# Rescheduling of the tail of the gated block: the first four output tiles finish on ScalarE and GpSimd, with mix, gate/up, pair-forming and transpose steps moved earlier

A Trainium2 kernel in raw Bass, reviewed for correctness before it was run.

## The reference

~~~python
import numpy as np
import jax
import jax.numpy as jnp
def _softmax(x, axis=-1):
    return jax.nn.softmax(x, axis=axis)
def _gelu(x):
    return jax.nn.gelu(x, approximate=True)
def _silu(x):
    return jax.nn.silu(x)
def _sigmoid(x):
    return jax.nn.sigmoid(x)
def _layernorm(x, axis=-1, eps=1e-05):
    m = jnp.mean(x, axis=axis, keepdims=True)
    v = jnp.var(x, axis=axis, keepdims=True)
    return (x - m) / jnp.sqrt(v + eps)
def _scatter_add(tgt, idx, src, axis=0):
    return tgt.at[idx].add(src)
def _segment_sum(src, seg, n):
    return jax.ops.segment_sum(src, seg, n)
kernel_name = 'mk_flamingo_gated_d1_seqx_r8_bae4a1'
def setup_inputs(seed: int=0):
    np.random.seed(seed)
    _w = jnp.asarray
    def _rec_inputs():
        import jax
        import jax.numpy as jnp
        _rk = jax.random.key(seed)
        x = 0.0003765 + 1 * jax.random.normal(jax.random.fold_in(_rk, 1), (8, 128, 256), jnp.float32)
        _lenS = 128 - jax.random.randint(jax.random.fold_in(_rk, 7), (8,), 0, max(1, 128 // 4) + 1, jnp.int32)
        _lenS2 = 128 - jax.random.randint(jax.random.fold_in(_rk, 8), (8,), 0, max(1, 128 // 4) + 1, jnp.int32)
        _ctx_2048P = jax.random.normal(jax.random.fold_in(_rk, 11), (8, 16, 256), jnp.float32)
        _ctx_2048c = jax.random.dirichlet(jax.random.fold_in(_rk, 511), 0.3 * jnp.ones((16,), jnp.float32), (8, 128))
        _ctx_2048t = jnp.einsum('bsk,bkd->bsd', _ctx_2048c, _ctx_2048P)
        _ctx_2048t = _ctx_2048t * jax.lax.rsqrt(jnp.mean(jnp.square(_ctx_2048t)) + 1e-12) * 0.953939
        ctx_2048 = -0.000292821 + 1.00034 * (_ctx_2048t + 0.3 * jax.random.normal(jax.random.fold_in(_rk, 611), (8, 128, 256), jnp.float32))
        _g = jax.random.normal(jax.random.fold_in(_rk, 9001), (2, 1), jnp.float32)
        _g = jnp.sign(_g) * jnp.maximum(jnp.abs(_g), 1.0) + (_g == 0) * 1.0
        g_xattn = _g[0]
        g_ffn = _g[1]
        return (x, ctx_2048, g_xattn, g_ffn)
    x, ctx_2048, g_xattn, g_ffn = _rec_inputs()
    def _L0_xattn_setup():
        import jax, jax.numpy as jnp
        import numpy as np
        key = jax.random.key(seed)
        k1, k2, k3, k4, k5 = jax.random.split(key, 5)
        B, D_MODEL, L = (2, 128, 256)
        HEAD_DIM = 8
        H = D_MODEL // HEAD_DIM
        return {'k': jax.random.normal(k1, (B, D_MODEL, L), dtype=jnp.float32), 'v': jax.random.normal(k2, (B, D_MODEL, L), dtype=jnp.float32), 'q': jax.random.normal(k3, (B, D_MODEL, L), dtype=jnp.float32), 'ssm_kernel': jax.random.normal(k4, (H, L), dtype=jnp.float32), 'D': jax.random.normal(k5, (H,), dtype=jnp.float32), 'head_dim': HEAD_DIM}
    _L0_xattn_all = _L0_xattn_setup()
    _L0_xattn_in = {k: v for k, v in _L0_xattn_all.items() if k in ('ssm_kernel', 'D')}
    del _L0_xattn_all
    def _L0_ffn_setup():
        import jax, jax.numpy as jnp
        import numpy as np
        EPS = 1e-05
        def _quant_weight(w):
            scale = jnp.mean(jnp.abs(w)) + EPS
            wq = jnp.clip(jnp.round(w / scale), -1.0, 1.0) * scale
            return w + jax.lax.stop_gradient(wq - w)
        def _quant_act(x):
            scale = jnp.maximum(jnp.max(jnp.abs(x), axis=-1, keepdims=True), EPS) / 127.0
            xq = jnp.clip(jnp.round(x / scale), -128.0, 127.0) * scale
            return x + jax.lax.stop_gradient(xq - x)
        def bitlinear(x, w):
            return jnp.einsum('bsi,oi->bso', _quant_act(x), _quant_weight(w))
        key = jax.random.key(seed)
        k1, k2, k3, k4 = jax.random.split(key, 4)
        d_model, d_ff = (256, 1024)
        B, S = (4, 256)
        x = jax.random.normal(k1, (B, S, d_model), dtype=jnp.float32)
        w_gate = jax.random.normal(k2, (d_ff, d_model), dtype=jnp.float32) * 0.02
        w_up = jax.random.normal(k3, (d_ff, d_model), dtype=jnp.float32) * 0.02
        w_down = jax.random.normal(k4, (d_model, d_ff), dtype=jnp.float32) * 0.02
        return {'x': x, 'w_gate': w_gate, 'w_up': w_up, 'w_down': w_down}
    _L0_ffn_all = _L0_ffn_setup()
    _L0_ffn_in = {k: v for k, v in _L0_ffn_all.items() if k in ('w_gate', 'w_up', 'w_down')}
    del _L0_ffn_all
    return {'x': x, 'ctx_2048': ctx_2048, 'g_xattn': g_xattn, 'g_ffn': g_ffn, 'L0_xattn_ssm_kernel': _L0_xattn_in['ssm_kernel'], 'L0_xattn_D': _L0_xattn_in['D'], 'L0_ffn_w_gate': _L0_ffn_in['w_gate'], 'L0_ffn_w_up': _L0_ffn_in['w_up'], 'L0_ffn_w_down': _L0_ffn_in['w_down']}
def reference(x, ctx_2048, g_xattn, g_ffn, L0_xattn_ssm_kernel, L0_xattn_D, L0_ffn_w_gate, L0_ffn_w_up, L0_ffn_w_down):
    import jax
    import jax.numpy as jnp
    def _L0_xattn_ref(k, v, q, ssm_kernel, D, head_dim):
        import jax, jax.numpy as jnp
        import numpy as np
        B, HD, L = k.shape
        H = HD // head_dim
        fft_size = 2 * L
        k_ = k.reshape(B, H, head_dim, L)
        v_ = v.reshape(B, H, head_dim, L)
        q_ = q.reshape(B, H, head_dim, L)
        kv = jnp.einsum('bhil,bhjl->bijhl', k_, v_)
        kv_f = jnp.fft.rfft(kv, n=fft_size)
        kernel_f = jnp.fft.rfft(ssm_kernel, n=fft_size)
        y = jnp.fft.irfft(kv_f * kernel_f, n=fft_size)[..., :L]
        out = y + kv * D[None, None, None, :, None]
        out = jnp.einsum('bijhl,bhil->bjhl', out, q_)
        out = jnp.transpose(out, (0, 2, 1, 3)).reshape(B, H * head_dim, L)
        return out.astype(k.dtype)
    def _L0_ffn_ref(x, w_gate, w_up, w_down):
        import jax, jax.numpy as jnp
        import numpy as np
        EPS = 1e-05
        def _quant_weight(w):
            scale = jnp.mean(jnp.abs(w)) + EPS
            wq = jnp.clip(jnp.round(w / scale), -1.0, 1.0) * scale
            return w + jax.lax.stop_gradient(wq - w)
        def _quant_act(x):
            scale = jnp.maximum(jnp.max(jnp.abs(x), axis=-1, keepdims=True), EPS) / 127.0
            xq = jnp.clip(jnp.round(x / scale), -128.0, 127.0) * scale
            return x + jax.lax.stop_gradient(xq - x)
        def bitlinear(x, w):
            return jnp.einsum('bsi,oi->bso', _quant_act(x), _quant_weight(w))
        gate = jax.nn.sigmoid(bitlinear(x, w_gate))
        up = bitlinear(x, w_up)
        h = gate * up
        return bitlinear(h, w_down)
    x = x + jnp.tanh(g_xattn[0]) * _L0_xattn_ref(ctx_2048, ctx_2048, _layernorm(x, axis=-1), L0_xattn_ssm_kernel, L0_xattn_D, 8)
    x = x + jnp.tanh(g_ffn[0]) * _L0_ffn_ref(_layernorm(x, axis=-1), L0_ffn_w_gate, L0_ffn_w_up, L0_ffn_w_down)
    return x
_drawn_inputs = setup_inputs
def setup_inputs(seed=0):
    import zlib
    import numpy as np
    out = dict(_drawn_inputs(seed))
    spreads = {}
    factors = {'L0_ffn_w_gate': 8.0, 'L0_ffn_w_up': 8.0, 'L0_ffn_w_down': 8.0}
    for name, (base, spread) in spreads.items():
        noise = np.random.default_rng([zlib.crc32(name.encode()), seed]).standard_normal(out[name].shape)
        drawn = base * np.exp(spread * noise) if base else spread * noise
        out[name] = jnp.asarray(drawn.astype(out[name].dtype))
    for name, factor in factors.items():
        out[name] = (out[name] * factor).astype(out[name].dtype)
    return out
~~~

## The kernel before

This version passed the check below.

~~~python
from contextlib import ExitStack
import concourse.bass as bass
from concourse import mybir
ALU = mybir.AluOpType
ACT = mybir.ActivationFunctionType
F32 = mybir.dt.float32
BF16 = mybir.dt.bfloat16
AX_X = mybir.AxisListType.X
LN_EPS = 1e-5
Q_EPS = 1e-5
ROUND = 12582912.0
P = 128
HD = 8
HB = HD // 2
PAIRS = 3 * HB * HB
GH = 4
def gated_block(nc, x, ctx_in, g_xattn, g_ffn, filt, D, w_gate, w_up, w_down, out):
    B, S, L = x.shape
    H = filt.shape[0]
    F = w_gate.shape[0]
    NH = 2
    BH = B // NH
    NP = B // 2
    LB = L // P
    KT = L // P
    FT = F // P
    NG = H // GH
    ROWS = LB * BH
    SLOTS = HD
    ACC = SLOTS // 4
    FW = 512
    NF = F // FW
    assert S == P and L == 2 * P and B == 8 and H * HD == P and F == 2 * FW
    with ExitStack() as ctx:
        def sb(name, shape, dt=F32):
            return ctx.enter_context(nc.sbuf_tensor(name, shape, dt))
        def ps(name, shape):
            return ctx.enter_context(nc.psum_tensor(name, shape, F32))
        def sem(name):
            return ctx.enter_context(nc.semaphore(name))
        x_sb = sb("x_sb", [P, B, L])
        ident = sb("ident", [P, P])
        flip = sb("flip", [P, P])
        identb = sb("identb", [P, P], BF16)
        skip = sb("skip", [H, 1])
        toep = sb("toep", [P, H, L])
        kT = sb("kT", [P, NH, NG, ROWS, GH, HD])
        qT = sb("qT", [P, NH, ROWS, H, HD])
        kk = sb("kk", [P, NH, NG, ROWS, GH, PAIRS])
        prod = sb("prod", [P, NH, SLOTS, ROWS, P])
        late = prod[:, 1].rearrange("p s r n -> p (s r n)")
        WN = F * L // P
        xn = late[:, WN:2 * WN].rearrange("p (b l) -> p b l", b=B)
        ctx_sb = sb("ctx_sb", [P, B, L])
        wint = [kT[:, 0].rearrange("p g r h i -> p (g r h i)").bitcast(BF16), sb("wint1", [P, WN], BF16)[:],
                sb("wint2", [P, WN], BF16)[:]]
        wgT = sb("wgT", [P, KT, F], BF16)
        wuT = sb("wuT", [P, KT, F], BF16)
        wdT = sb("wdT", [P, FT, L], BF16)
        x1 = ctx_sb
        ones = sb("ones", [P, P])
        free = kk[:, 0].rearrange("p g r h c -> p (g r h c)")
        ln2 = free[:, 0:B * L].rearrange("p (b l) -> p b l", b=B)
        xq = free[:, B * L:B * L * 3 // 2].bitcast(BF16).rearrange("p (b l) -> p b l", b=B)
        xqT = free[:, B * L * 3 // 2:2 * B * L].bitcast(BF16).rearrange("p (b k t) -> p b k t", b=B, k=KT)
        sig = sb("sig", [P, 2, FW])
        ffn = sb("ffn", [P, 2 * WN])
        hid = [ffn[:, 0:F], ffn[:, F:2 * F], free[:, 2 * B * L:2 * B * L + F], free[:, 2 * B * L + F:2 * B * L + 2 * F]]
        hq = ffn[:, 2 * F:3 * F].bitcast(BF16).rearrange("p (n f) -> p n f", n=2)
        hqT = ffn[:, 3 * F:4 * F].bitcast(BF16).rearrange("p (n f t) -> p n f t", n=2, t=P)
        wraw = [late[:, 0:WN], ffn[:, 0:WN], ffn[:, WN:2 * WN]]
        sigf = sig[:].rearrange("p n c -> p (n c)")
        filt_sb = sigf[0:H, 0:L]
        taps = sigf[0:H, L:2 * L + P]
        junk = sigf.bitcast(BF16)
        y_sb = x_sb
        gains = sb("gains", [P, 2])
        tg = sb("tg", [P, 2])
        warm = sb("warm", [P, 1])
        stats = sb("stats", [P, B, 6])
        mv = sb("mv", [P, B, 2])
        rstd = sb("rstd", [P, B])
        veps = sb("veps", [P, B])
        neghalf = sb("neghalf", [P, B])
        stats2 = sb("stats2", [P, B, 6])
        mv2 = sb("mv2", [P, B, 2])
        rstd2 = sb("rstd2", [P, B])
        veps2 = sb("veps2", [P, B])
        negmean = sb("negmean", [P, BH])
        wabs = sb("wabs", [P, 3])
        wscale = sb("wscale", [P, 3])
        winv = sb("winv", [P, 3])
        dscale = sb("dscale", [P, 1])
        roundc = sb("roundc", [P, 1])
        unround = sb("unround", [P, 1])
        amax = sb("amax", [P, B])
        xs = sb("xs", [P, B])
        xinv = sb("xinv", [P, B])
        xrec = sb("xrec", [P, B])
        gs = sb("gs", [P, B])
        us = sb("us", [P, B])
        hm = sb("hm", [P, B])
        hs = sb("hs", [P, B])
        xam = sb("xam", [P, B])
        hrec = sb("hrec", [P, B])
        hinv = sb("hinv", [P, B])
        os_ = sb("os_", [P, B])
        taps_dram = nc.dram_tensor("taps_dram", (H, P + L), F32, kind="Internal").ap()
        conv = ps("conv", [P, 3, 512])
        gate = ps("gate", [P, 512])
        up = ps("up", [P, 2, 512])
        tr = ps("tr", [P, 512])
        acc = ps("acc", [P, 512])
        early = [gate[:], up[:, 0, :], up[:, 1, :], acc[:]]
        turned = [b.bitcast(BF16) for b in early[0:3]]
        s_ctx = [sem(f"ctx_loaded{i}") for i in range(NH)]
        s_x = [sem(f"x_loaded{i}") for i in range(NH)]
        s_taps = sem("taps_loaded")
        s_skip = sem("skip_loaded")
        s_tapsz = sem("taps_cleared")
        s_tapsd = sem("taps_added")
        s_tapsw = sem("taps_written")
        s_toep = [sem(f"toep_loaded{i}") for i in range(NG)]
        s_g = sem("gains_loaded")
        s_w = [sem(f"w_loaded{i}") for i in range(3)]
        s_const = sem("constants_set")
        s_ident = sem("ident_set")
        s_tg = sem("tanh_done")
        s_st = sem("ln1_stats")
        s_mv = sem("ln1_meanvar")
        s_rs = sem("ln1_rstd")
        s_vp = sem("ln1_veps")
        s_xn = sem("ln1_done")
        s_early = sem("early_transposed")
        s_earlyc = sem("early_copied")
        s_kk0 = sem("first_pairs_formed")
        s_kk = sem("pairs_formed")
        s_conv = sem("head_convolved")
        s_prod = sem("head_products")
        s_add1 = sem("addends_halved_once")
        s_add = sem("addends_halved")
        s_wabs = sem("w_abs_summed")
        s_wsum = sem("w_abs_total")
        s_wsc = sem("w_scales")
        s_dsc = sem("down_scale")
        s_wround = sem("w_rounded")
        s_wT = sem("w_turned")
        s_wTc = sem("w_turned_copied")
        s_wint = sem("w_integers")
        s_mix = sem("pair_mixed")
        s_x1 = sem("residual_done")
        s_mv2 = sem("ln2_meanvar")
        s_ln2 = sem("x_scale_chain")
        s_gs = sem("gate_scale_done")
        s_nm = sem("negated_mean")
        s_center = sem("x1_centred")
        s_xinv = sem("x_inverse_scale")
        s_lnr = sem("x_rounded")
        s_vp2 = sem("ln2_veps")
        s_rs2 = sem("ln2_rstd")
        s_xq = sem("x_quantised")
        s_xqp = sem("xq_transposed")
        s_xqT = sem("xq_copied")
        s_gate = sem("gate_done")
        s_up = sem("up_done")
        s_sig = sem("sigmoid_done")
        s_hid = sem("hidden_done")
        s_hch = sem("hidden_scale_chain")
        s_os = sem("out_scale_done")
        s_hr = sem("hidden_rounded")
        s_hq = sem("hidden_quantised")
        s_hp = sem("hidden_transposed")
        s_hT = sem("hidden_copied")
        s_y = sem("ffn_done")
        s_fin = sem("final_done")
        s_out = sem("out_stored")
        block = ctx.enter_context(nc.Block())
        WSUM_AT = {0: 6, 1: 9, 2: 14}
        TURN_W_AT = {0: -1, 1: 1, 2: 5}
        DVE_PAIRS = {(0, 0): 1, (0, 2): 2, (1, 0): 3}
        POOL_PAIRS = {(0, 1): 1, (0, 3): 2, (1, 1): 3, (1, 2): 4, (1, 3): 5}
        MIX_AT = 3
        XQ_AT = 12
        GU_AT = {0: 13, 1: 15}
        @block.sync
        def _(sp):
            def load_half(dst, src, s, done):
                sp.dma_start(dst[:, s * BH:(s + 1) * BH, :],
                             src[s * BH:(s + 1) * BH].rearrange("b p l -> p b l")).then_inc(done, 16)
            sp.dma_start(filt_sb, filt).then_inc(s_taps, 16)
            load_half(ctx_sb, ctx_in, 0, s_ctx[0])
            load_half(x_sb, x, 0, s_x[0])
            sp.wait_ge(s_tapsd, 2)
            sp.dma_start(taps_dram, taps).then_inc(s_tapsw, 16)
            load_half(ctx_sb, ctx_in, 1, s_ctx[1])
            sp.wait_ge(s_tapsw, 16)
            def load_toep(g):
                sp.dma_start(toep[:, g * GH:(g + 1) * GH], bass.AP(
                    taps_dram.tensor, g * GH * (P + L), [[1, P], [P + L, GH], [1, L]])).then_inc(s_toep[g], 16)
            def load_weight(i, w):
                sp.dma_start(wraw[i].rearrange("p (t d) -> p t d", d=w.shape[1]),
                             w.rearrange("(t p) d -> p t d", p=P)).then_inc(s_w[i], 16)
            load_toep(0)
            load_half(x_sb, x, 1, s_x[1])
            load_toep(1)
            load_weight(0, w_gate)
            load_toep(2)
            load_weight(1, w_up)
            load_toep(3)
            load_weight(2, w_down)
            for t in range(B):
                sp.wait_ge(s_fin, t + 1)
                sp.dma_start(out[t], y_sb[:, t, :]).then_inc(s_out, 16)
            sp.wait_ge(s_out, 16 * B)
        def hidden_bank(t):
            return (tr[:] if t < BH or t % 2 == 0 else conv[:, 0, :]).bitcast(BF16)
        def xq_bank(n):
            return (tr[:], conv[:, 2, :], tr[:])[n].bitcast(BF16)
        def out_bank(t):
            return (acc[:] if t < BH or t % 2 == 0 else conv[:, 1, :])[:, 0:L]
        def gate_bank(n):
            return gate[:] if n < NF * BH or n % 2 == 0 else conv[:, 2, :]
        def mix_bank(p):
            return (acc[:], tr[:], conv[:, 0, :], conv[:, 1, :])[p]
        def form_pairs(eng, s, g):
            kg = kT[:, s, g].rearrange("p r h i -> p (r h) i")
            og = kk[:, s, g].rearrange("p r h c -> p (r h) c")
            n = ROWS * GH
            for blk, i0, j0 in ((0, 0, 0), (1, HB, HB), (2, 0, HB)):
                o = og[:, :, blk * HB * HB:(blk + 1) * HB * HB].rearrange("p n (i j) -> p n i j", i=HB)
                a = kg[:, :, i0:i0 + HB].unsqueeze(3).to_broadcast([P, n, HB, HB])
                b = kg[:, :, j0:j0 + HB].unsqueeze(2).to_broadcast([P, n, HB, HB])
                last = eng.tensor_tensor(o, a, b, ALU.mult)
            return last
        @block.gpsimd
        def _(pool):
            pool.dma_start(skip[:], D.unsqueeze(1)).then_inc(s_skip, 16)
            nc.gpsimd.memset(ident[:], 0.0).then_inc(s_const, 1)
            nc.gpsimd.memset(identb[:], 0.0).then_inc(s_const, 1)
            nc.gpsimd.memset(flip[:], 0.0).then_inc(s_const, 1)
            pool.wait_ge(s_const, 3)
            nc.gpsimd.affine_select(out=ident[:], in_=ident[:], compare_op=ALU.not_equal, fill=1.0,
                                    base=0, pattern=[[-1, P]], channel_multiplier=1).then_inc(s_ident, 1)
            nc.gpsimd.affine_select(out=identb[:], in_=identb[:], compare_op=ALU.not_equal, fill=1.0,
                                    base=0, pattern=[[-1, P]], channel_multiplier=1).then_inc(s_ident, 1)
            nc.gpsimd.affine_select(out=flip[:], in_=flip[:], compare_op=ALU.not_equal, fill=1.0,
                                    base=1 - P, pattern=[[1, P]], channel_multiplier=1).then_inc(s_ident, 1)
            pool.dma_start(gains[:, 0:1], g_xattn.unsqueeze(0).to_broadcast([P, 1])).then_inc(s_g, 16)
            pool.dma_start(gains[:, 1:2], g_ffn.unsqueeze(0).to_broadcast([P, 1])).then_inc(s_g, 16)
            nc.gpsimd.memset(neghalf[:], -0.5).then_inc(s_const, 1)
            nc.gpsimd.memset(ones[:], 1.0).then_inc(s_const, 1)
            pool.wait_ge(s_const, 5)
            def rstd_of_half(s):
                pool.wait_ge(s_vp, s + 1)
                half = slice(s * BH, (s + 1) * BH)
                nc.gpsimd.tensor_tensor(rstd[:, half], veps[:, half], neghalf[:, half], ALU.pow).then_inc(s_rs, 1)
            def pairs(s, g):
                form_pairs(nc.gpsimd, s, g).then_inc(s_kk, 1)
            halved = [0]
            def halve(s, h0, n=GH):
                pool.wait_ge(s_prod, s * H + h0 + n)
                c = slice(h0 * HD, (h0 + n) * HD)
                lo = prod[:, s, 0:4, :, c].rearrange("p s r (h a j) -> p (s r) h a j", a=2, j=HB)
                hi = prod[:, s, 4:8, :, c].rearrange("p s r (h a j) -> p (s r) h a j", a=2, j=HB)
                for a in range(2):
                    nc.gpsimd.tensor_tensor(lo[:, :, :, a], lo[:, :, :, a], hi[:, :, :, 1 - a], ALU.add).then_inc(s_add1, 1)
                halved[0] += 1
                pool.wait_ge(s_add1, 2 * halved[0])
                nc.gpsimd.tensor_tensor(prod[:, s, 0:2, :, c], prod[:, s, 0:2, :, c], prod[:, s, 2:4, :, c],
                                        ALU.add).then_inc(s_add, 1)
            def rstd_of(n, b0, nb):
                pool.wait_ge(s_vp2, n + 1)
                nc.gpsimd.tensor_tensor(rstd2[:, b0:b0 + nb], veps2[:, b0:b0 + nb], neghalf[:, 0:nb],
                                        ALU.pow).then_inc(s_rs2, 1)
            def integers(t):
                pool.wait_ge(s_hr, t + 1)
                if t >= 2:
                    pool.wait_ge(s_hp, t - 1)
                nc.gpsimd.tensor_scalar(hq[:, t % 2, :], hid[t % 4], -ROUND, 1.0, ALU.add,
                                        ALU.mult).then_inc(s_hq, 1)
            rstd_of_half(0)
            pool.wait_ge(s_earlyc, 2)
            pairs(0, 1)
            pairs(0, 3)
            rstd_of_half(1)
            halve(0, 0)
            pairs(1, 1)
            halve(0, 4)
            halve(0, 8)
            halve(0, 12, 2)
            halve(0, 14, 2)
            pairs(1, 2)
            rstd_of(0, 0, 4)
            pairs(1, 3)
            halve(1, 0)
            halve(1, 4)
            halve(1, 8)
            halve(1, 12, 2)
            halve(1, 14, 2)
            integers(0)
            integers(1)
            rstd_of(1, 4, 2)
            rstd_of(2, 6, 2)
            for t in range(2, B):
                integers(t)
        @block.scalar
        def _(act):
            def copy_k(n, s, lb):
                act.wait_ge(s_early, n + 1)
                nc.scalar.copy(kT[:, s, :, lb * BH:(lb + 1) * BH].rearrange("p g b h i -> p b g (h i)"),
                               early[n % 4].rearrange("p (b g c) -> p b g c", b=BH, g=NG)).then_inc(s_earlyc, 1)
            def copy_q(n, s, lb):
                act.wait_ge(s_early, n + 1)
                nc.scalar.copy(qT[:, s, lb * BH:(lb + 1) * BH].rearrange("p b h i -> p (b h i)"),
                               early[n % 4]).then_inc(s_earlyc, 1)
            def sum_abs(i):
                act.wait_ge(s_w[i], 16)
                if i:
                    act.wait_ge(s_wabs, i)
                else:
                    act.wait_ge(s_tapsw, 16)
                nc.scalar.activation(junk, wraw[i], ACT.Abs, accum_out=wabs[:, i:i + 1]).then_inc(s_wabs, 1)
            def round_weight(i):
                act.wait_ge(s_wsc, 2 * (i + 1))
                nc.scalar.activation(wraw[i], wraw[i], ACT.Identity, bias=roundc[:],
                                     scale=winv[:, i:i + 1]).then_inc(s_wround, 1)
            def sign_weight(i):
                act.wait_ge(s_wround, i + 1)
                if i == 0:
                    act.wait_ge(s_kk, NG // 2)
                    act.wait_ge(s_kk0, NG // 2)
                nc.scalar.activation(wint[i], wraw[i], ACT.Sign, bias=unround[:]).then_inc(s_wint, 1)
            def copy_weight(i):
                for c in range(2):
                    n = 2 * i + c
                    act.wait_ge(s_wT, n + 1)
                    dst = (wgT, wuT)[i][:, c, :] if i < 2 else \
                        wdT[:, c * 4:(c + 1) * 4, :].rearrange("p f o -> p (f o)")
                    nc.scalar.copy(dst, turned[n % 3]).then_inc(s_wTc, 1)
            act.wait_ge(s_tapsz, 3)
            nc.scalar.activation(warm[:], roundc[:], ACT.Sigmoid)
            for lb in range(LB):
                copy_k(lb, 0, lb)
            for lb in range(LB):
                copy_k(2 + lb, 1, lb)
            act.wait_ge(s_g, 32)
            nc.scalar.activation(tg[:], gains[:], ACT.Tanh).then_inc(s_tg, 1)
            act.wait_ge(s_tapsz, 3)
            for lb in range(LB):
                copy_q(4 + lb, 0, lb)
            sum_abs(0)
            for lb in range(LB):
                copy_q(6 + lb, 1, lb)
            sum_abs(1)
            round_weight(0)
            sign_weight(0)
            sum_abs(2)
            round_weight(1)
            sign_weight(1)
            copy_weight(0)
            round_weight(2)
            sign_weight(2)
            copy_weight(1)
            copy_weight(2)
            act.wait_ge(s_nm, 1)
            for b in range(BH):
                nc.scalar.activation(ln2[:, b], x1[:, b], ACT.Identity, bias=negmean[:, b:b + 1]).then_inc(s_center, 1)
            act.wait_ge(s_xinv, 1)
            for b in range(BH):
                nc.scalar.activation(ln2[:, b], ln2[:, b], ACT.Identity, bias=roundc[:],
                                     scale=xinv[:, b:b + 1]).then_inc(s_lnr, 1)
            act.wait_ge(s_lnr, BH)
            nc.scalar.activation(xq[:, 0:BH].rearrange("p b l -> p (b l)"), ln2[:, 0:BH].rearrange("p b l -> p (b l)"),
                                 ACT.Identity, bias=unround[:]).then_inc(s_xq, 1)
            def copy_xq(n, b0, nb):
                act.wait_ge(s_xqp, n + 1)
                nc.scalar.copy(xqT[:, b0:b0 + nb].rearrange("p b k t -> p (b k t)"), xq_bank(n)[:, 0:nb * L]).then_inc(s_xqT, 1)
            def sigmoid(t):
                for f in range(NF):
                    n = NF * t + f
                    act.wait_ge(s_gate, n + 1)
                    if n >= 2:
                        act.wait_ge(s_hid, n - 1)
                    nc.scalar.activation(sig[:, n % 2, :], gate_bank(n), ACT.Sigmoid,
                                         scale=gs[:, t:t + 1]).then_inc(s_sig, 1)
            def round_hidden(t):
                act.wait_ge(s_hch, 4 * (t + 1))
                nc.scalar.activation(hid[t % 4], hid[t % 4], ACT.Identity, bias=roundc[:],
                                     scale=hinv[:, t:t + 1]).then_inc(s_hr, 1)
            def copy_hidden(t):
                act.wait_ge(s_hp, t + 1)
                if t >= 2:
                    act.wait_ge(s_y, t - 1)
                nc.scalar.copy(hqT[:, t % 2].rearrange("p f t -> p (f t)"), hidden_bank(t)).then_inc(s_hT, 1)
            act.wait_ge(s_wabs, 3)
            act.wait_ge(s_gs, 1)
            copy_xq(0, 0, 4)
            sigmoid(0)
            sigmoid(1)
            round_hidden(0)
            copy_hidden(0)
            sigmoid(2)
            round_hidden(1)
            copy_hidden(1)
            sigmoid(3)
            round_hidden(2)
            round_hidden(3)
            copy_hidden(2)
            copy_xq(1, 4, 2)
            act.wait_ge(s_gs, 2)
            copy_hidden(3)
            sigmoid(4)
            copy_xq(2, 6, 2)
            sigmoid(5)
            round_hidden(4)
            act.wait_ge(s_gs, 3)
            sigmoid(6)
            copy_hidden(4)
            round_hidden(5)
            sigmoid(7)
            copy_hidden(5)
            round_hidden(6)
            copy_hidden(6)
            round_hidden(7)
            copy_hidden(7)
        @block.vector
        def _(dve):
            nc.vector.memset(taps, 0.0).then_inc(s_tapsz, 1)
            nc.vector.memset(roundc[:], ROUND).then_inc(s_tapsz, 1)
            nc.vector.memset(unround[:], -ROUND).then_inc(s_tapsz, 1)
            dve.wait_ge(s_taps, 16)
            dve.wait_ge(s_skip, 16)
            dve.wait_ge(s_tapsz, 3)
            nc.vector.tensor_copy(taps[:, 0:L], filt_sb[:, ::-1]).then_inc(s_tapsd, 1)
            dve.wait_ge(s_tapsd, 1)
            nc.vector.tensor_tensor(taps[:, L - 1:L], taps[:, L - 1:L], skip[:], ALU.add).then_inc(s_tapsd, 1)
            def ln_stats(s):
                half = slice(s * BH, (s + 1) * BH)
                dve.wait_ge(s_x[s], 16)
                for b in range(s * BH, (s + 1) * BH):
                    nc.vector.bn_stats(stats[:, b], x_sb[:, b]).then_inc(s_st, 1)
                dve.wait_ge(s_st, (s + 1) * BH)
                for b in range(s * BH, (s + 1) * BH):
                    nc.vector.bn_aggr(mv[:, b], stats[:, b]).then_inc(s_mv, 1)
                dve.wait_ge(s_mv, (s + 1) * BH)
                nc.vector.tensor_scalar(veps[:, half], mv[:, half, 1], LN_EPS, None, ALU.add).then_inc(s_vp, 1)
            def ln_apply(s):
                dve.wait_ge(s_rs, s + 1)
                for b in range(s * BH, (s + 1) * BH):
                    nc.vector.tensor_scalar(xn[:, b].rearrange("p (a l) -> p a l", a=LB)[:, :, ::-1],
                                            x_sb[:, b].rearrange("p (a l) -> p a l", a=LB), mv[:, b, 0:1],
                                            rstd[:, b:b + 1], ALU.subtract, ALU.mult).then_inc(s_xn, 1)
            ln_stats(0)
            dve.wait_ge(s_earlyc, 2)
            form_pairs(nc.vector, 0, 0).then_inc(s_kk0, 1)
            ln_apply(0)
            form_pairs(nc.vector, 0, 2).then_inc(s_kk0, 1)
            ln_stats(1)
            def products(s, h):
                n = s * H + h
                dve.wait_ge(s_conv, n + 1)
                z = conv[:, n % 3, 0:ROWS * PAIRS].rearrange("p (r c) -> p r c", r=ROWS)
                zac = z[:, :, 0:2 * HB * HB].rearrange("p r (i j) -> p r i j", i=HD)
                zb = z[:, :, 2 * HB * HB:PAIRS].rearrange("p r (i j) -> p r i j", i=HB)
                q = qT[:, s, :, h]
                pr = prod[:, s, :, :, h * HD:(h + 1) * HD].rearrange("p s r j -> p r s j")
                nc.vector.tensor_tensor(pr[:, :, :, 0:HB], q.unsqueeze(3).to_broadcast([P, ROWS, HD, HB]),
                                        zac, ALU.mult)
                nc.vector.tensor_tensor(pr[:, :, 0:HB, HB:HD], q[:, :, 0:HB].unsqueeze(3).to_broadcast([P, ROWS, HB, HB]),
                                        zb, ALU.mult)
                nc.vector.tensor_tensor(pr[:, :, HB:HD, HB:HD], q[:, :, HB:HD].unsqueeze(3).to_broadcast([P, ROWS, HB, HB]),
                                        zb.rearrange("p r i j -> p r j i"), ALU.mult).then_inc(s_prod, 1)
            def weight_scale(i):
                dve.wait_ge(s_wsum, i + 1)
                c = slice(i, i + 1)
                nc.vector.tensor_scalar(wscale[:, c], tr[:, c], 1.0 / (F * L), Q_EPS, ALU.mult, ALU.add).then_inc(s_wsc, 1)
                dve.wait_ge(s_wsc, 2 * i + 1)
                nc.vector.reciprocal(winv[:, c], wscale[:, c]).then_inc(s_wsc, 1)
            dve.wait_ge(s_earlyc, 6)
            for h in range(H):
                if h == 3:
                    ln_apply(1)
                if h == 9:
                    form_pairs(nc.vector, 1, 0).then_inc(s_kk0, 1)
                for i in range(3):
                    if h == WSUM_AT[i] + 1:
                        weight_scale(i)
                products(0, h)
            dve.wait_ge(s_tg, 1)
            nc.vector.tensor_tensor(dscale[:], wscale[:, 2:3], tg[:, 1:2], ALU.mult).then_inc(s_dsc, 1)
            dve.wait_ge(s_wint, 1)
            def residual(p):
                dve.wait_ge(s_mix, p + 1)
                two = slice(2 * p, 2 * p + 2)
                nc.vector.scalar_tensor_tensor(
                    out=x1[:, two].rearrange("p b l -> p (b l)"), in0=mix_bank(p), scalar=tg[:, 0:1],
                    in1=x_sb[:, two].rearrange("p b l -> p (b l)"), op0=ALU.mult, op1=ALU.add).then_inc(s_x1, 1)
                dve.wait_ge(s_x1, p + 1)
                for b in (2 * p, 2 * p + 1):
                    nc.vector.bn_stats(stats2[:, b], x1[:, b]).then_inc(s_mv2, 1)
            def mean_var(b0, nb):
                dve.wait_ge(s_mv2, 2 * b0 + nb)
                for b in range(b0, b0 + nb):
                    nc.vector.bn_aggr(mv2[:, b], stats2[:, b]).then_inc(s_mv2, 1)
                dve.wait_ge(s_mv2, 2 * (b0 + nb))
                nc.vector.tensor_scalar(veps2[:, b0:b0 + nb], mv2[:, b0:b0 + nb, 1], LN_EPS, None, ALU.add).then_inc(s_vp2, 1)
            ln2_steps = [0]
            def quantise_first():
                bs = slice(0, BH)
                def step(ins):
                    ins.then_inc(s_ln2, 1)
                    ln2_steps[0] += 1
                    dve.wait_ge(s_ln2, ln2_steps[0])
                dve.wait_ge(s_center, BH)
                step(nc.vector.tensor_reduce(amax[:, bs], ln2[:, bs], AX_X, ALU.max, apply_absolute_value=True))
                dve.wait_ge(s_rs2, 1)
                step(nc.vector.tensor_tensor(xam[:, bs], amax[:, bs], rstd2[:, bs], ALU.mult))
                step(nc.vector.tensor_scalar(xs[:, bs], xam[:, bs], Q_EPS, 1.0 / 127, ALU.max, ALU.mult))
                step(nc.vector.reciprocal(xrec[:, bs], xs[:, bs]))
                nc.vector.tensor_tensor(xinv[:, bs], xrec[:, bs], rstd2[:, bs], ALU.mult).then_inc(s_xinv, 1)
                nc.vector.tensor_scalar(gs[:, bs], xs[:, bs], wscale[:, 0:1], None, ALU.mult).then_inc(s_gs, 1)
                step(nc.vector.tensor_scalar(us[:, bs], xs[:, bs], wscale[:, 1:2], None, ALU.mult))
            def quantise_x(n, b0, nb):
                bs = slice(b0, b0 + nb)
                def step(ins, wait=True):
                    ins.then_inc(s_ln2, 1)
                    ln2_steps[0] += 1
                    if wait:
                        dve.wait_ge(s_ln2, ln2_steps[0])
                for b in range(b0, b0 + nb):
                    step(nc.vector.tensor_scalar(ln2[:, b], x1[:, b], mv2[:, b, 0:1], None, ALU.subtract), b == b0 + nb - 1)
                step(nc.vector.tensor_reduce(amax[:, bs], ln2[:, bs], AX_X, ALU.max, apply_absolute_value=True))
                dve.wait_ge(s_rs2, n + 1)
                step(nc.vector.tensor_tensor(xam[:, bs], amax[:, bs], rstd2[:, bs], ALU.mult))
                step(nc.vector.tensor_scalar(xs[:, bs], xam[:, bs], Q_EPS, 1.0 / 127, ALU.max, ALU.mult))
                step(nc.vector.reciprocal(xrec[:, bs], xs[:, bs]))
                step(nc.vector.tensor_tensor(xinv[:, bs], xrec[:, bs], rstd2[:, bs], ALU.mult))
                for b in range(b0, b0 + nb):
                    step(nc.vector.tensor_scalar(ln2[:, b], ln2[:, b], xinv[:, b:b + 1], ROUND, ALU.mult, ALU.add),
                         b == b0 + nb - 1)
                nc.vector.tensor_scalar(xq[:, bs].rearrange("p b l -> p (b l)"), ln2[:, bs].rearrange("p b l -> p (b l)"),
                                        -ROUND, None, ALU.add).then_inc(s_xq, 1)
                nc.vector.tensor_scalar(gs[:, bs], xs[:, bs], wscale[:, 0:1], None, ALU.mult).then_inc(s_gs, 1)
                step(nc.vector.tensor_scalar(us[:, bs], xs[:, bs], wscale[:, 1:2], None, ALU.mult), False)
            def hidden(t):
                for f in range(NF):
                    n = NF * t + f
                    dve.wait_ge(s_sig, n + 1)
                    dve.wait_ge(s_up, n + 1)
                    if t >= 4:
                        dve.wait_ge(s_hq, t - 3)
                    elif n == 0:
                        dve.wait_ge(s_wint, 3)
                    nc.vector.tensor_tensor(hid[t % 4][:, f * FW:(f + 1) * FW], up[:, n % 2, :],
                                            sig[:, n % 2, :], ALU.mult).then_inc(s_hid, 1)
                dve.wait_ge(s_hid, NF * (t + 1))
                c = slice(t, t + 1)
                def step(k, ins):
                    ins.then_inc(s_hch, 1)
                    dve.wait_ge(s_hch, 4 * t + k)
                dve.wait_ge(s_ln2, us_ready[t])
                step(1, nc.vector.tensor_reduce(hm[:, c], hid[t % 4], AX_X, ALU.max, apply_absolute_value=True))
                step(2, nc.vector.tensor_scalar(hs[:, c], hm[:, c], us[:, c], Q_EPS, ALU.mult, ALU.max))
                step(3, nc.vector.reciprocal(hrec[:, c], hs[:, c]))
                nc.vector.tensor_scalar(hinv[:, c], hrec[:, c], us[:, c], 127.0, ALU.mult, ALU.mult).then_inc(s_hch, 1)
                nc.vector.tensor_scalar(os_[:, c], hs[:, c], dscale[:], 1.0 / 127, ALU.mult, ALU.mult).then_inc(s_os, 1)
            def final(t):
                dve.wait_ge(s_y, t + 1)
                dve.wait_ge(s_os, t + 1)
                nc.vector.scalar_tensor_tensor(
                    out=y_sb[:, t], in0=out_bank(t), scalar=os_[:, t:t + 1],
                    in1=x1[:, t], op0=ALU.mult, op1=ALU.add).then_inc(s_fin, 1)
            us_ready = {}
            for k in range(H):
                products(1, k)
                if k == MIX_AT:
                    residual(0)
                if k == MIX_AT + 1:
                    residual(1)
                    mean_var(0, 4)
                    nc.vector.tensor_scalar(negmean[:], mv2[:, 0:BH, 0], -1.0, None, ALU.mult).then_inc(s_nm, 1)
                if k == MIX_AT + 3:
                    quantise_first()
                    us_ready |= {t: ln2_steps[0] for t in range(4)}
            hidden(0)
            hidden(1)
            residual(2)
            mean_var(4, 2)
            residual(3)
            mean_var(6, 2)
            hidden(2)
            final(0)
            quantise_x(1, 4, 2)
            us_ready |= {t: ln2_steps[0] for t in (4, 5)}
            hidden(3)
            final(1)
            quantise_x(2, 6, 2)
            final(2)
            us_ready |= {t: ln2_steps[0] for t in (6, 7)}
            hidden(4)
            final(3)
            hidden(5)
            hidden(6)
            final(4)
            hidden(7)
            final(5)
            final(6)
            final(7)
        @block.tensor
        def _(pe):
            def turn_input(n, src, b0, lb):
                if n >= 4:
                    pe.wait_ge(s_earlyc, n - 3)
                for i in range(BH):
                    block_in = src[:, b0 + i, lb * P:(lb + 1) * P]
                    last = nc.tensor.transpose(early[n % 4][:, i * P:(i + 1) * P], block_in, ident[:])
                last.then_inc(s_early, 1)
            pe.wait_ge(s_ident, 3)
            pe.wait_ge(s_ctx[0], 16)
            for lb in range(LB):
                turn_input(lb, ctx_sb, 0, lb)
            pe.wait_ge(s_ctx[1], 16)
            for lb in range(LB):
                turn_input(2 + lb, ctx_sb, BH, lb)
            def convolve(s, h):
                n = s * H + h
                if h % GH == 0:
                    g = h // GH
                    if s == 0:
                        pe.wait_ge(s_toep[g], 16)
                    if (s, g) in DVE_PAIRS:
                        pe.wait_ge(s_kk0, DVE_PAIRS[s, g])
                    else:
                        pe.wait_ge(s_kk, POOL_PAIRS[s, g])
                if n >= 3:
                    pe.wait_ge(s_prod, n - 2)
                z = conv[:, n % 3, 0:ROWS * PAIRS]
                pairs = kk[:, s, h // GH, :, h % GH, :]
                half = BH * PAIRS
                nc.tensor.matmul(z[:, half:2 * half], toep[:, h, 0:P], pairs[:, 0:BH], start=True, stop=False,
                                 skip_group_check=True)
                nc.tensor.matmul(z, toep[:, h, P:L], pairs, start=False, stop=True,
                                 skip_group_check=True).then_inc(s_conv, 1)
            def sum_weight(i):
                pe.wait_ge(s_wabs, i + 1)
                pe.wait_ge(s_const, 5)
                if i:
                    pe.wait_ge(s_wsc, 2 * i - 1)
                nc.tensor.matmul(tr[:, i:i + 1], ones[:], wabs[:, i:i + 1], start=True, stop=True).then_inc(s_wsum, 1)
            def turn_weight(i):
                pe.wait_ge(s_wint, i + 1)
                for c in range(2):
                    n = 2 * i + c
                    if n >= 3:
                        pe.wait_ge(s_wTc, n - 2)
                    for q in range(8):
                        if i < 2:
                            src = wint[i][:, q * L + c * P:q * L + (c + 1) * P]
                        else:
                            f, o = c * 4 + q // 2, q % 2
                            src = wint[i][:, o * F + f * P:o * F + (f + 1) * P]
                        last = nc.tensor.transpose(turned[n % 3][:, q * P:(q + 1) * P], src, identb[:])
                    last.then_inc(s_wT, 1)
            pe.wait_ge(s_xn, BH)
            for lb in range(LB):
                turn_input(4 + lb, xn, 0, lb)
            for h in range(H):
                convolve(0, h)
                if h == 5:
                    pe.wait_ge(s_xn, 2 * BH)
                    for lb in range(LB):
                        turn_input(6 + lb, xn, BH, lb)
                for i in range(3):
                    if h == WSUM_AT[i]:
                        sum_weight(i)
            pe.wait_ge(s_earlyc, 8)
            turn_weight(0)
            def mix(p):
                s = p // 2
                pe.wait_ge(s_add, (NG + 1) * (s + 1))
                dst = mix_bank(p)
                for i in range(2):
                    for lb in range(LB):
                        c = (i * LB + lb) * P
                        for a in range(ACC):
                            last = nc.tensor.matmul(dst[:, c:c + P], prod[:, s, a, lb * BH + 2 * (p % 2) + i, :], flip[:],
                                                    start=(a == 0), stop=(a == ACC - 1))
                last.then_inc(s_mix, 1)
            def turn_xq(n, b0, nb):
                pe.wait_ge(s_xq, n + 1)
                if n == 2:
                    pe.wait_ge(s_hT, BH)
                for b in range(nb):
                    for k in range(KT):
                        c = (b * KT + k) * P
                        last = nc.tensor.transpose(xq_bank(n)[:, c:c + P], xq[:, b0 + b, k * P:(k + 1) * P], identb[:])
                last.then_inc(s_xqp, 1)
            def gate_up(t):
                if t in (0, 4, 6):
                    pe.wait_ge(s_xqT, {0: 1, 4: 2, 6: 3}[t])
                if t == 0:
                    pe.wait_ge(s_wTc, 6)
                for f in range(NF):
                    n = NF * t + f
                    if n:
                        pe.wait_ge(s_sig, n if n <= NF * BH else n - 1)
                    for k in range(KT):
                        last = nc.tensor.matmul(gate_bank(n), xqT[:, t, k, :], wgT[:, k, f * FW:(f + 1) * FW],
                                                start=(k == 0), stop=(k == KT - 1))
                    last.then_inc(s_gate, 1)
                    if n >= 2:
                        pe.wait_ge(s_hid, n - 1)
                    for k in range(KT):
                        last = nc.tensor.matmul(up[:, n % 2, :], xqT[:, t, k, :], wuT[:, k, f * FW:(f + 1) * FW],
                                                start=(k == 0), stop=(k == KT - 1))
                    last.then_inc(s_up, 1)
            def turn_hidden(t):
                pe.wait_ge(s_hq, t + 1)
                for f in range(FT):
                    last = nc.tensor.transpose(hidden_bank(t)[:, f * P:(f + 1) * P], hq[:, t % 2, f * P:(f + 1) * P], identb[:])
                last.then_inc(s_hp, 1)
            def down(t):
                pe.wait_ge(s_hT, t + 1)
                if 0 < t <= BH:
                    pe.wait_ge(s_fin, t)
                elif t > BH + 1:
                    pe.wait_ge(s_fin, t - 1)
                elif t == 0:
                    pe.wait_ge(s_x1, 2)
                for f in range(FT):
                    last = nc.tensor.matmul(out_bank(t), hqT[:, t % 2, f, :], wdT[:, f, :],
                                            start=(f == 0), stop=(f == FT - 1))
                last.then_inc(s_y, 1)
            for k in range(H):
                convolve(1, k)
                for i in range(3):
                    if k == TURN_W_AT[i]:
                        turn_weight(i)
                if k == MIX_AT:
                    mix(0)
                    mix(1)
                if k == XQ_AT:
                    turn_xq(0, 0, 4)
                for t in range(BH):
                    if k == GU_AT.get(t):
                        gate_up(t)
            pe.wait_ge(s_prod, 2 * H)
            mix(2)
            mix(3)
            turn_hidden(0)
            gate_up(2)
            down(0)
            pe.wait_ge(s_hT, 1)
            turn_hidden(1)
            gate_up(3)
            down(1)
            pe.wait_ge(s_hT, 2)
            turn_hidden(2)
            down(2)
            pe.wait_ge(s_hT, 3)
            turn_hidden(3)
            turn_xq(1, 4, 2)
            gate_up(4)
            down(3)
            turn_xq(2, 6, 2)
            gate_up(5)
            pe.wait_ge(s_xqT, 3)
            gate_up(6)
            turn_hidden(4)
            down(4)
            gate_up(7)
            pe.wait_ge(s_x1, 4)
            turn_hidden(5)
            down(5)
            pe.wait_ge(s_hT, 5)
            turn_hidden(6)
            down(6)
            pe.wait_ge(s_hT, 6)
            turn_hidden(7)
            down(7)
_INS = ['x', 'ctx_2048', 'g_xattn', 'g_ffn', 'L0_xattn_ssm_kernel', 'L0_xattn_D', 'L0_ffn_w_gate', 'L0_ffn_w_up',
        'L0_ffn_w_down']
def kernel(**inputs):
    import numpy as np
    import concourse.bacc as bacc
    from concourse.bass_utils import run_bass_kernel_spmd
    nc = bacc.Bacc("TRN2", target_bir_lowering=False, num_devices=1)
    arrays, args = {}, []
    for name in _INS:
        a = np.ascontiguousarray(inputs[name])
        arrays[name] = a
        args.append(nc.dram_tensor(name, a.shape, mybir.dt.from_np(a.dtype), kind="ExternalInput").ap())
    x = inputs['x']
    args.append(nc.dram_tensor("out", x.shape, F32, kind="ExternalOutput").ap())
    gated_block(nc, *args)
    r = run_bass_kernel_spmd(nc, [arrays], core_ids=[0])
    return r.results[0]["out"]
~~~

## The change

The change takes the first four `final` steps off VectorE. ScalarE scales the down-projection out of PSUM into `y_sb` (`scale_out`), and GpSimd adds the residual (`add_residual`), with `s_scaled` and `s_fin1` carrying the hand-offs. The first attention mixes start one head earlier, and `gate_up(0)` is split over the last two convolutions. The later `gate_up` and `turn_xq` calls and the GpSimd pair products also move forward, so that TensorE waits less.

~~~diff
--- before.py
+++ after.py
@@ -171,18 +171,20 @@
         s_hq = sem("hidden_quantised")
         s_hp = sem("hidden_transposed")
         s_hT = sem("hidden_copied")
         s_y = sem("ffn_done")
+        s_scaled = sem("out_scaled")
+        s_fin1 = sem("first_finals_done")
         s_fin = sem("final_done")
         s_out = sem("out_stored")
         block = ctx.enter_context(nc.Block())
         WSUM_AT = {0: 6, 1: 9, 2: 14}
         TURN_W_AT = {0: -1, 1: 1, 2: 5}
         DVE_PAIRS = {(0, 0): 1, (0, 2): 2, (1, 0): 3}
         POOL_PAIRS = {(0, 1): 1, (0, 3): 2, (1, 1): 3, (1, 2): 4, (1, 3): 5}
-        MIX_AT = 3
+        MIX_AT = 2
         XQ_AT = 12
-        GU_AT = {0: 13, 1: 15}
+        GU_AT = {14: (0, 0), 15: (0, 1)}
         @block.sync
         def _(sp):
             def load_half(dst, src, s, done):
                 sp.dma_start(dst[:, s * BH:(s + 1) * BH, :],
@@ -208,9 +210,12 @@
             load_weight(1, w_up)
             load_toep(3)
             load_weight(2, w_down)
             for t in range(B):
-                sp.wait_ge(s_fin, t + 1)
+                if t < BH:
+                    sp.wait_ge(s_fin1, t + 1)
+                else:
+                    sp.wait_ge(s_fin, t + 1 - BH)
                 sp.dma_start(out[t], y_sb[:, t, :]).then_inc(s_out, 16)
             sp.wait_ge(s_out, 16 * B)
         def hidden_bank(t):
             return (tr[:] if t < BH or t % 2 == 0 else conv[:, 0, :]).bitcast(BF16)
@@ -277,32 +282,42 @@
                 if t >= 2:
                     pool.wait_ge(s_hp, t - 1)
                 nc.gpsimd.tensor_scalar(hq[:, t % 2, :], hid[t % 4], -ROUND, 1.0, ALU.add,
                                         ALU.mult).then_inc(s_hq, 1)
+            def add_residual(t):
+                pool.wait_ge(s_scaled, t + 1)
+                nc.gpsimd.tensor_tensor(y_sb[:, t], y_sb[:, t], x1[:, t], ALU.add).then_inc(s_fin1, 1)
             rstd_of_half(0)
             pool.wait_ge(s_earlyc, 2)
             pairs(0, 1)
             pairs(0, 3)
             rstd_of_half(1)
+            pairs(1, 1)
             halve(0, 0)
-            pairs(1, 1)
             halve(0, 4)
             halve(0, 8)
             halve(0, 12, 2)
             halve(0, 14, 2)
             pairs(1, 2)
+            pairs(1, 3)
             rstd_of(0, 0, 4)
-            pairs(1, 3)
             halve(1, 0)
             halve(1, 4)
             halve(1, 8)
             halve(1, 12, 2)
             halve(1, 14, 2)
             integers(0)
-            integers(1)
             rstd_of(1, 4, 2)
             rstd_of(2, 6, 2)
-            for t in range(2, B):
+            integers(1)
+            integers(2)
+            add_residual(0)
+            add_residual(1)
+            integers(3)
+            add_residual(2)
+            integers(4)
+            add_residual(3)
+            for t in range(5, B):
                 integers(t)
         @block.scalar
         def _(act):
             def copy_k(n, s, lb):
@@ -391,8 +406,13 @@
                 act.wait_ge(s_hp, t + 1)
                 if t >= 2:
                     act.wait_ge(s_y, t - 1)
                 nc.scalar.copy(hqT[:, t % 2].rearrange("p f t -> p (f t)"), hidden_bank(t)).then_inc(s_hT, 1)
+            def scale_out(t):
+                act.wait_ge(s_y, t + 1)
+                act.wait_ge(s_os, t + 1)
+                act.wait_ge(s_x1, t // 2 + 1)
+                nc.scalar.activation(y_sb[:, t], out_bank(t), ACT.Identity, scale=os_[:, t:t + 1]).then_inc(s_scaled, 1)
             act.wait_ge(s_wabs, 3)
             act.wait_ge(s_gs, 1)
             copy_xq(0, 0, 4)
             sigmoid(0)
@@ -403,17 +423,21 @@
             round_hidden(1)
             copy_hidden(1)
             sigmoid(3)
             round_hidden(2)
+            copy_xq(1, 4, 2)
+            scale_out(0)
+            copy_hidden(2)
             round_hidden(3)
-            copy_hidden(2)
-            copy_xq(1, 4, 2)
             act.wait_ge(s_gs, 2)
+            scale_out(1)
+            sigmoid(4)
             copy_hidden(3)
-            sigmoid(4)
-            copy_xq(2, 6, 2)
+            scale_out(2)
             sigmoid(5)
             round_hidden(4)
+            scale_out(3)
+            copy_xq(2, 6, 2)
             act.wait_ge(s_gs, 3)
             sigmoid(6)
             copy_hidden(4)
             round_hidden(5)
@@ -588,18 +612,14 @@
             mean_var(4, 2)
             residual(3)
             mean_var(6, 2)
             hidden(2)
-            final(0)
             quantise_x(1, 4, 2)
             us_ready |= {t: ln2_steps[0] for t in (4, 5)}
             hidden(3)
-            final(1)
             quantise_x(2, 6, 2)
-            final(2)
             us_ready |= {t: ln2_steps[0] for t in (6, 7)}
             hidden(4)
-            final(3)
             hidden(5)
             hidden(6)
             final(4)
             hidden(7)
@@ -694,14 +714,14 @@
                     for k in range(KT):
                         c = (b * KT + k) * P
                         last = nc.tensor.transpose(xq_bank(n)[:, c:c + P], xq[:, b0 + b, k * P:(k + 1) * P], identb[:])
                 last.then_inc(s_xqp, 1)
-            def gate_up(t):
+            def gate_up(t, fs=range(NF)):
                 if t in (0, 4, 6):
                     pe.wait_ge(s_xqT, {0: 1, 4: 2, 6: 3}[t])
                 if t == 0:
                     pe.wait_ge(s_wTc, 6)
-                for f in range(NF):
+                for f in fs:
                     n = NF * t + f
                     if n:
                         pe.wait_ge(s_sig, n if n <= NF * BH else n - 1)
                     for k in range(KT):
@@ -721,11 +741,11 @@
                 last.then_inc(s_hp, 1)
             def down(t):
                 pe.wait_ge(s_hT, t + 1)
                 if 0 < t <= BH:
-                    pe.wait_ge(s_fin, t)
+                    pe.wait_ge(s_scaled, t)
                 elif t > BH + 1:
-                    pe.wait_ge(s_fin, t - 1)
+                    pe.wait_ge(s_fin, t - 1 - BH)
                 elif t == 0:
                     pe.wait_ge(s_x1, 2)
                 for f in range(FT):
                     last = nc.tensor.matmul(out_bank(t), hqT[:, t % 2, f, :], wdT[:, f, :],
@@ -740,11 +760,12 @@
                     mix(0)
                     mix(1)
                 if k == XQ_AT:
                     turn_xq(0, 0, 4)
-                for t in range(BH):
-                    if k == GU_AT.get(t):
-                        gate_up(t)
+                if k in GU_AT:
+                    t, f = GU_AT[k]
+                    gate_up(t, [f])
+            gate_up(1)
             pe.wait_ge(s_prod, 2 * H)
             mix(2)
             mix(3)
             turn_hidden(0)
@@ -753,18 +774,18 @@
             pe.wait_ge(s_hT, 1)
             turn_hidden(1)
             gate_up(3)
             down(1)
+            turn_xq(1, 4, 2)
             pe.wait_ge(s_hT, 2)
             turn_hidden(2)
+            gate_up(4)
             down(2)
             pe.wait_ge(s_hT, 3)
             turn_hidden(3)
-            turn_xq(1, 4, 2)
-            gate_up(4)
+            gate_up(5)
             down(3)
             turn_xq(2, 6, 2)
-            gate_up(5)
             pe.wait_ge(s_xqT, 3)
             gate_up(6)
             turn_hidden(4)
             down(4)
~~~

## The check

The check is the build for the chip, then a run in the instruction-level simulator with its race detector on. The run must end, and the outputs must be finite and agree with the reference within bounds. The ways it can end:

A. it passes
B. a data race: two accesses to the same memory (SBUF, PSUM or DRAM) that nothing orders, a PSUM bank conflict among them
C. a semaphore race: a wait that different increments can meet, or an increment or clear that is not ordered with a wait and can change what the wait sees
D. deadlock or hang: instructions wait on each other for ever, whether the build finds the cycle, the simulator stops, or the run times out
E. NaN or inf turns up in an output or on the way
F. wrong values: finite, but they differ from the reference by more than the check allows
G. a read of memory that was never written or still holds another tile's data, or an access out of bounds
H. the build refuses the kernel: no space, an operand or instruction that the hardware rules do not allow, or a check of the builder such as low-precision accumulation
I. the chip stops the program with an error

## The review, before the run

**GpSimd pair products (`kT[:, 1]`).** `pairs(1, 1)` now stands directly after `rstd_of_half(1)`, ahead of `halve(0, 0)`. It reads `kT[:, 1, 1]`. ScalarE writes that area in `copy_k(2, 1, 0)` and `copy_k(3, 1, 1)`, which raise `s_earlyc` to 3 and 4.

The GpSimd waits before this point are `s_const` 3 and 5, `s_vp` 1, `s_earlyc` 2 and `s_vp` 2. `s_earlyc` 2 covers only half 0. `s_vp` 2 comes from `ln_stats(1)`. Up to there VectorE has itself seen, from other engines, only `s_earlyc` 2, `s_rs` 1 and the `filt`, `skip` and x loads; its `dve.wait_ge(s_earlyc, 6)` comes later. The x half-1 DMA is ordered after the taps write, not after any ScalarE copy.

In the old order `halve(0, 0)` waited for `s_prod` 4, and products follow `s_earlyc` 6, so half 1 was ordered transitively. That chain is gone, and nothing now orders ScalarE's write before GpSimd's read. By estimated time the copies finish first, because six GpSimd products precede the read. The data would therefore probably be right and not NaN, but the accesses are unordered.

**ScalarE and TensorE order around `turn_xq(1)`.** ScalarE runs `round_hidden(2)`, `copy_xq(1, 4, 2)`, `scale_out(0)`. `copy_xq(1)` waits for `s_xqp` 2, which only `turn_xq(1, 4, 2)` supplies.

TensorE runs `gate_up(3)`, `down(1)`, `turn_xq(1, 4, 2)`. `down(1)` executes `pe.wait_ge(s_scaled, t)` with t = 1, which only `scale_out(0)` supplies.

TensorE therefore waits for `scale_out(0)`, which sits behind `copy_xq(1)`, which waits for a transpose behind `down(1)`. This is a closed cycle. It is reached much later than the `kT` read, after both sets of products.

**Checked and found safe.**
- `acc` reuse: `down(1..4)` wait for `s_scaled` 1..4. `down(6)` and `down(7)` wait for `s_fin` 1 and 2, which are `final(4)` and `final(5)`. `down(5)` uses `conv[:, 1]` after `s_x1` 4.
- Stores: `s_fin1` reaches 4 for tiles 0..3 and `s_fin` reaches 4 for tiles 4..7. The SP thresholds match.
- `y_sb` aliases `x_sb`: `scale_out` waits for `s_x1` at `t // 2 + 1`, so `residual` has read the tile first. `add_residual` waits for `s_scaled`.
- `MIX_AT = 2`: `mix(0)` needs `s_add` 5, which needs `s_prod` 16, already complete. `tr` is free because `weight_scale(2)` precedes product 15.
- `POOL_PAIRS`: the GpSimd order still gives counts 3, 4, 5 for (1,1), (1,2), (1,3).
- `gate_up(0, [0])` and `[1]`: n = 1 waits for `s_sig` 1 and needs no `s_hid`. `gate_up(1)` comes after the last convolution, so `s_hid` 1 is reachable.
- `rstd_of(1)` and `rstd_of(2)` before `integers(1)`: both depend on `mix(2)` and `mix(3)`, which need `s_add` 10, raised earlier on GpSimd.
- `conv[:, 2]`: `turn_xq(1)` follows `s_prod` 32. Gate n = 9 follows `s_xqT` 2.
- Numerics: scale, then add, in fp32 matches the old fused operation closely.

**Which comes first.** Both faults stand on lines of code. The unordered `kT` read executes early, before `convolve(1, 4)` can use it, while the cycle closes only near the FFN tail. A detector that checks each access as it happens reports the race first. One that reports only after the run would let the hang come first.

Least trust: `pairs(1, 1)` placed before `halve(0, 0)` under only `pool.wait_ge(s_earlyc, 2)`.

A 1%, B 58%, C 1%, D 37%, E 0.5%, F 0.5%, G 1%, H 0.5%, I 0.5%.

Forecast: B

## The result

The version failed with a data race.

~~~text
RaceCondition: Single-core race (core 0)
READ(kT) without proper synchronization with prior op WRITE(kT) which is Activation instruction #4, but this READ is only synchronized with Activation instructions through #3.
Prior Instruction I-220 : ACT TensorCopy wait:S[early_transposed]>=3 out=[dt.float32@kT_set+1024:[[2048, 128], [32, 4], [256, 4], [1, 32]]] in=[dt.float32@up_set+512:[[1024, 128], [1, 512]]]  update:S[early_copied]++1
Current Instruction I-116 :  PL TensorTensor out=[dt.float32@kk_set+7680:[[12288, 128], [48, 32], [1, 16]]] in=[dt.float32@kT_set+1280:[[2048, 128], [8, 32], [1, 4], [0, 4]], dt.float32@kT_set+1280:[[2048, 128], [8, 32], [0, 4], [1, 4]]] op=AluOpType.mult 
~~~

## The repair

A later version passed the same check. Against the failing version:

~~~diff
--- before.py
+++ after.py
@@ -291,6 +291,7 @@
             pairs(0, 1)
             pairs(0, 3)
             rstd_of_half(1)
+            pool.wait_ge(s_earlyc, 4)
             pairs(1, 1)
             halve(0, 0)
             halve(0, 4)
@@ -422,14 +423,14 @@
             sigmoid(2)
             round_hidden(1)
             copy_hidden(1)
+            scale_out(0)
             sigmoid(3)
             round_hidden(2)
             copy_xq(1, 4, 2)
-            scale_out(0)
+            scale_out(1)
             copy_hidden(2)
             round_hidden(3)
             act.wait_ge(s_gs, 2)
-            scale_out(1)
             sigmoid(4)
             copy_hidden(3)
             scale_out(2)
@@ -603,7 +604,7 @@
                     residual(1)
                     mean_var(0, 4)
                     nc.vector.tensor_scalar(negmean[:], mv2[:, 0:BH, 0], -1.0, None, ALU.mult).then_inc(s_nm, 1)
-                if k == MIX_AT + 3:
+                if k == MIX_AT + 4:
                     quantise_first()
                     us_ready |= {t: ln2_steps[0] for t in range(4)}
             hidden(0)
@@ -758,6 +759,7 @@
                         turn_weight(i)
                 if k == MIX_AT:
                     mix(0)
+                if k == MIX_AT + 1:
                     mix(1)
                 if k == XQ_AT:
                     turn_xq(0, 0, 4)
~~~

## Which parts matter

Each of these was run through the same check:

- the repair without its part at lines 606 to 606 (from `if k == MIX_AT + 3:`) of the failing version: passed the check
- the repair without its part at lines 761 to 761 (from `mix(1)`) of the failing version: passed the check
- only the part of the repair at lines 294 to 294 (from `pairs(1, 1)`) of the failing version: deadlocked ("DeadlockException: Deadlock detected! / simulate(): machine quiescent with 32 timeline(s) still parked — deadlock: /   core 0 I-1172: parked on DeviceAcquire { device: Engine { engine: PE, component: WAIT_STAGE }, role: OTHER, parts: DeviceParts { mask: 65535, mode: 0 } }")
- the repair without its part at lines 425 to 425 (from `sigmoid(3)`) of the failing version: deadlocked ("DeadlockException: Deadlock detected! / simulate(): machine quiescent with 32 timeline(s) still parked — deadlock: /   core 0 I-1168: parked on DeviceAcquire { device: Engine { engine: PE, component: WAIT_STAGE }, role: OTHER, parts: DeviceParts { mask: 65535, mode: 0 } }")
- the repair without its part at lines 428 to 428 (from `scale_out(0)`) of the failing version: failed with a data race ("RaceCondition: Single-core race (core 0) / WRITE(x_sb) without proper synchronization with prior op WRITE(x_sb) which is Pool instruction #70, but this WRITE is only synchronized with Pool instructions through #68. / Prior Instruction I-190 :  PL TensorTensor wait:S[out_scaled]>=1 out=[dt.float32@x_sb_set:[[2048, 128], [1, 256]]] in=[dt.float32@x_sb_set:[[2048, 128], [1, 256]], dt.float32@ctx_sb_set:[[2048, 128], [1, 256]]] op=AluOpType.add  update:S[first_finals_done]++1")
- the repair without its part at lines 432 to 432 (from `scale_out(1)`) of the failing version: failed with a data race ("PsumBankConflict: PSUM bank conflict (core 0): Activation READ(acc) and the earlier PE WRITE(acc) both use PSUM bank 7, partitions 0-31, and nothing orders them: the earlier instruction is PE instruction #279 and engine Activation is only synchronized with PE instructions through #263. Two engines may not access one 2048-byte PSUM bank within the same 32-partition quadrant at the same time, reads included and whether or not their bytes overlap (here partitions 0-127 on PE and 0-127 on Activation): the bank is one single-ported RAM per partition and the h")

## Why

**The race.** The change put `pairs(1, 1)` directly after `rstd_of_half(1)` and before `halve(0, 0)`. It reads `kT[:, 1, 1]`. One half of `kT` holds 4·8·4·8 = 1024 elements per partition and one group 256, so the read starts at 1024 + 256 = 1280. The message gives `kT_set+1280`. The output at 7680 = 6144 + 1536 is half 1, group 1 of `kk`, first block.

The earlier write at `kT_set+1024` waits for `early_transposed` 3. That is `copy_k(2, 1, 0)`, since `copy_k` waits for `n + 1`. On ScalarE the `warm` activation is number 1, the two half-0 copies are 2 and 3, and this copy is 4.

GpSimd's only direct wait for the copies at that point is `pool.wait_ge(s_earlyc, 2)`, which reaches number 3. Its wait for `s_vp` 2 adds nothing. VectorE itself had waited only for `s_earlyc` 2 when it ran `ln_stats(1)`. That is the message's "Activation instruction #4", with GpSimd synchronized "only … through #3".

Before the change, `halve(0, 0)` came first and waited for `s_prod` 4. Products follow `dve.wait_ge(s_earlyc, 6)`, so half 1 was ordered through VectorE. Moving one call removed an order that no line stated.

**What removes it.** The added `pool.wait_ge(s_earlyc, 4)` does. ScalarE raises `s_earlyc` in program order and its first four increments are the four `copy_k` calls, so 4 means all of `kT` is written. This is a real order, not silence. It also covers `pairs(1, 2)` and `pairs(1, 3)`, which come later on GpSimd.

**A second fault behind it.** With only that wait, the run deadlocked.

- ScalarE's order is `round_hidden(2)`, `copy_xq(1, 4, 2)`, `scale_out(0)`.
- TensorE's order is `gate_up(3)`, `down(1)`, `turn_xq(1, 4, 2)`.

`down(1)` waits for `s_scaled` 1, raised by `scale_out(0)`, which stands behind `copy_xq(1, 4, 2)`. That copy waits for `s_xqp` 2, raised by `turn_xq(1, 4, 2)`, which stands behind `down(1)`. The tool's text, as printed, names one of 32 parked timelines, at TensorE's wait stage; the cycle comes from reading the code.

Putting `scale_out(0)` before `sigmoid(3)` breaks the cycle. Its own waits then need nothing from TensorE later than `down(0)`, which precedes `gate_up(3)`. Without that part, `scale_out(1)` would be the first to raise `s_scaled`, still behind `copy_xq(1, 4, 2)`, and the run deadlocked.

**The other parts.**

- Without the part at 428, `scale_out(0)` stands twice and `scale_out(1)` is gone. The second copy writes tile 0 of `x_sb` again after GpSimd's `add_residual(0)`, and the run raced.
- Without the part at 432, `scale_out(1)` stands twice. The first lets `down(2)` write `acc` while the second reads it, and the run reported a bank conflict.
- Both are effects of splitting a move. They do not show that `scale_out(1)` had to leave its old place.
- Moving `quantise_first` to `MIX_AT + 4` and `mix(1)` to `MIX_AT + 1` is unrelated to either fault: each was dropped alone and the check passed. Dropping both was not run.

**Not settled.** The smallest repair by reading is the wait plus moving `scale_out(0)` alone, with `scale_out(1)` left where it was; not run. No run tells how far apart in time the copy and the read were.

## On a chip

Yes, it could do harm: nothing orders GpSimd's read after ScalarE's write, and the Trainium skill's "Trainium Architecture — The Big Picture" says that engines run in parallel and synchronise only through semaphores, so pair products could be formed from old `kT` bytes and give wrong values. How likely that is on silicon is not shown. The second fault is a cycle of waits in the code and would hang a chip as well.

## The review in hindsight

The review was right. The deciding step was to list the GpSimd waits in front of the moved call and to find that "`s_earlyc` 2 covers only half 0". It then checked that `s_vp` 2 brought no later ScalarE order, and named the old path through `s_prod` 4 that had vanished. The count in the tool message agrees with it.

It also found the cycle between `copy_xq(1, 4, 2)`, `scale_out(0)`, `down(1)` and `turn_xq(1, 4, 2)`, which the run with only the added wait bears out as a deadlock. Its 37% on D came from not knowing when the detector reports. Placing the `kT` read early and the cycle in the FFN tail was sound ground for B. No real flaw is visible in the argument.

## What to carry to other kernels

When a call moves ahead of another on one engine, list the waits that the overtaken call made, including what its producers had themselves waited for, and check which of them the moved call relied on. Here a wait on a product count had carried the order for an unrelated buffer. When two engines' queues are both reordered, write the two orders side by side and look for a wait whose supplier stands behind the other's wait. After one fault is found keep looking: here the race hid a deadlock.
